# A change to a kernel

A Trainium2 kernel in raw Bass. Each change is traced through the code before it is run; then its result is given, and at the end why.

## The inputs

From the reference program:

~~~python
kernel_name = 'mk_flamingo_gated_d2_seqx_r8_3b70f5'
~~~

The reference program's inputs, by name, type and shape:

~~~text
x: float32 [32, 128, 128]
ctx_1024: float32 [32, 128, 128]
g_xattn: float32 [2]
g_ffn: float32 [2]
L0_xattn_ifgate_w: float32 [16, 384]
L0_xattn_ifgate_b: float32 [16]
L0_xattn_outnorm_w: float32 [128]
L0_ffn_W1: float32 [512, 128]
L0_ffn_b1: float32 [512]
L0_ffn_W2: float32 [128, 512]
L0_ffn_b2: float32 [128]
L1_ffn_gate_weight: float32 [8, 128]
L1_ffn_w1: float32 [8, 512, 128]
L1_ffn_b1: float32 [8, 512]
L1_ffn_w2: float32 [8, 128, 512]
L1_ffn_b2: float32 [8, 128]
~~~

## The kernel

This version passes the check below. Parts that the changes do not touch are left out, as marked.

~~~python
from contextlib import ExitStack
import concourse.bass as bass
import concourse.mybir as mybir
F32 = mybir.dt.float32
BF16 = mybir.dt.bfloat16
I32 = mybir.dt.int32
U32 = mybir.dt.uint32
ALU = mybir.AluOpType
ACT = mybir.ActivationFunctionType
AX = mybir.AxisListType.X
P = 128
B = 32
D = 128
NH, DH = 8, 16
HID = 512
NC = HID // P
E = 8
G4 = B // 4
TOK = B * P
KTH = 4 * 128 * 6
MAGIC = 12582912.0
BIG = 1e30
LN_EPS, NORM_EPS, BACKEND_EPS = 1e-5, 1e-6, 5e-5
GATE_CAP = 15.0
VW = DH + 1
RC = 32
NRC = P // RC
SHIFT = [31] + [29 - 2 * n for n in range(15)] + [0]
ROUNDS = len(SHIFT)
RW = P + 1
def program(nc, x, ctx_, g_x, g_f, if_w, if_b, on_w, a_w1, a_b1, a_w2, a_b2, gate_w, m_w1, m_b1, m_w2, m_b2, out):
    with ExitStack() as stack:
        def sb(name, shape, dt=F32):
            return stack.enter_context(nc.sbuf_tensor(name, shape, dt))
        def sem(name):
            return stack.enter_context(nc.semaphore(name))
        def dram(name, shape, dt):
            return nc.dram_tensor(name, shape, dt)
        xs = sb("xs", [P, B, D])
        cs = sb("cs", [P, B, D])
        xn_w1 = sb("xn_w1", [P, B * D])
        kT_w2 = sb("kT_w2", [P, B * D])
        A = sb("A", [P, 16384])
        Bm = sb("Bm", [P, 14848])
        slab = sb("slab", [P, 2048])
        slab2 = sb("slab2", [P, 512])
        PS = stack.enter_context(nc.psum_tensor("PS", [P, 8, 512], F32))
# ... lines 48 to 146 left out
        eT = sb("eT", [P, 2, B])
        aa_tmp = Bm[:, 10752:14848].rearrange("p (b d) -> p b d", b=B)
        wraw = slab[:, 0:1024].rearrange("p (s c) -> p s c", s=2)
        wcp = slab[:, 1024:2048].rearrange("p (s c) -> p s c", s=2)
        lg = A[:, 15360:15616].rearrange("p (b e) -> p b e", b=B)
        gts = A[:, 15616:15872].rearrange("p (b e) -> p b e", b=B)
        gtT = A[0:32, 15872:16128].rearrange("p (s t) -> p s t", s=2)
        sel = sb("sel", [P, 16])
        seli = sb("seli", [P, 16], U32)
        key, flip, top, step = (seli[:, k:k + 1] for k in range(4))
        cand, digit = seli[:, 4:7], seli[:, 8:11]
        ykept = Bm[:, 0:4096].rearrange("p (e c) -> p e c", e=E)
        gbias = Bm[:, 4096:8192]
        d_dram = dram("d_scratch", (B, P, P), F32).ap()
        r_dram = dram("r_scratch", (B, RW, RW), F32).ap()
        k_dram = dram("k_scratch", (B, P, P), BF16).ap()
        S = {n: sem(n) for n in (
            "pool_step", "dve_step", "act_step",
            "consts_made", "small_in", "b2_in", "small_turned", "small_kept", "tg_in_ready", "tg_ready",
            "csq_done", "bn_done", "ln_sqrt", "ln_done", "q_turned", "c_turned", "q_kept", "k_kept",
            "gates_summed", "gates_biased", "gates_capped", "nlf_ready", "cumsum_done", "a_ready", "a_turned",
            "m_ready", "m_turned", "m_tok_ready", "expnm_ready", "parts_ready", "mblk_ready", "vaug_ready",
# ... lines 169 to 176 left out
            "raw_turned", "raw_kept", "w_split",
            "x4_turned", "x4_kept", "x4_split", "logits_done", "count_ready", "count_all", "gates_ready", "late_added", "bias_added", "gb_kept",
            "gt_turned", "gt_kept", "gb_done", "gb_added", "h_ready", "h_gelu", "h_high", "h_low_even", "h_low_odd", "y_ready",
            "y_added", "stored")}
        x_in = [sem(f"x_in{c}") for c in range(4)]
        ctx_in = [sem(f"ctx_in{c}") for c in range(4)]
        d_in = [sem(f"d_in{c}") for c in range(2)]
        raw_in = [sem(f"raw_in{c}") for c in range(2)]
        def bank(n, a=0, b=512):
            return PS[:, n, a:b]
        def bankb(n):
            return PS[:, n, 0:256].bitcast(BF16)
        def g4(ap, g):
            return ap[:, 4 * g:4 * g + 4]
        def four(ap):
            return ap.rearrange("p (k t) -> p k t", k=4)
        def rep(ap, n):
            return ap.unsqueeze(1).to_broadcast([ap.shape[0], n, ap.shape[1]])
        def heads(m):
            return oall[:, bass.ds(m * 4, 4), :].rearrange("p b (h w) -> p (b h) w", h=NH)
        def last(ap, n):
            return ap.unsqueeze(2).to_broadcast([ap.shape[0], ap.shape[1], n])
        def raw_load(pool, n):
            if n < E:
                dst, src = four(wraw[:, n % 2, :]), m_w1[n].rearrange("(c p) d -> p c d", c=NC)
            else:
                dst, src = wraw[:, n % 2, :], m_w2[n - E]
            pool.dma_start(dst, src).then_inc(raw_in[n % 2], 16)
        def steps_out(sp, c):
            sp.wait_ge(S["k_cut"], c + 1)
            for q in range(4):
                sp.dma_start(k_dram[:, RC * c + 8 * q:RC * c + 8 * q + 8], ch_d[32 * q:32 * q + 32]).then_inc(S["k_out"], 16)
            sp.wait_ge(S["k_out"], 64 * (c + 1))
            sp.dma_start(kb[0:B, RC * c:RC * c + RC], k_dram[:, RC * c:RC * c + RC]).then_inc(S["k_in"], 16)
        def back_steps(dve, link, c):
# ... lines 212 to 215 left out
            dve.tensor_tensor(ch_g, r9[:, 0:8, 0:P], r9[:, 0:8, 1:RW], ALU.is_le)
            dve.tensor_tensor(ch_m, r9[:, 1:9, 0:P], ch_m, ALU.is_ge).then_inc(S["left_ready"], 1)
            dve.wait_ge(S["k_made"], c + 1)
            fl = lambda v: v.rearrange("p r j -> p (r j)")
# ... lines 220 to 226 left out
        def _(sp):
# ... lines 228 to 232 left out
            for c in range(4):
                sp.dma_start(xs[:, 8 * c:8 * c + 8], x[8 * c:8 * c + 8].rearrange("b t d -> t b d")).then_inc(x_in[c], 16)
                sp.dma_start(cs[:, 8 * c:8 * c + 8], ctx_[8 * c:8 * c + 8].rearrange("b t d -> t b d")).then_inc(ctx_in[c], 16)
                if c == 0:
# ... lines 237 to 250 left out
            for c in range(NRC):
                sp.wait_ge(S["row_done"], RC * (c + 1))
                lo = 0 if c == 0 else 1
                sp.dma_start(r_dram[:, RC * c + lo:RC * c + RC + 1], rring[0:B, c % 2, lo:RC + 1]).then_inc(S["r_out"], 16)
                if c + 2 < NRC:
                    sp.dma_start(dring[0:B, c % 2], d_dram[:, RC * (c + 2):RC * (c + 3)]).then_inc(d_in[c % 2], 16)
                sp.wait_ge(S["r_out"], 16 * (c + 1))
                if c >= 1:
                    sp.wait_ge(S["left_ready"], c)
                for q in range(4):
                    rows = r_dram[:, RC * c + 8 * q:RC * c + 8 * q + 9]
                    sp.dma_start(r9[32 * q:32 * q + 32], rows).then_inc(S["r9_in"], 16)
                if c >= 1:
                    steps_out(sp, c - 1)
            steps_out(sp, NRC - 1)
            for blk in range(2):
                sp.wait_ge(S["bias_added"], blk + 1)
                sp.dma_start(out[4 * blk:4 * blk + 4].rearrange("b t d -> t b d"), g4(xs, blk)).then_inc(S["stored"], 16)
            with sp.Fori(2, G4) as blk:
                sp.wait_ge(S["y_added"], blk * E + (E + 2))
                sp.dma_start(out[bass.ds(blk * 4, 4)].rearrange("b t d -> t b d"),
                             xs[:, bass.ds(blk * 4, 4)]).then_inc(S["stored"], 16)
            sp.wait_ge(S["stored"], 16 * G4)
        @block.gpsimd
        def _(pool):
            steps = [0]
            def link(ins):
                steps[0] += 1
                ins.then_inc(S["pool_step"], 1)
                pool.wait_ge(S["pool_step"], steps[0])
# ... lines 281 to 293 left out
            pool.affine_select(out=identb[:], in_=identb[:], compare_op=ALU.not_equal, fill=1.0, base=0, pattern=line, channel_multiplier=-1)
            pool.affine_select(out=tri[:], in_=tri[:], compare_op=ALU.is_ge, fill=0.0, base=0, pattern=line, channel_multiplier=-1)
            pool.affine_select(out=neg[:], in_=neg[:], compare_op=ALU.is_ge, fill=-BIG, base=0, pattern=line, channel_multiplier=-1).then_inc(S["consts_made"], 1)
            for c in range(4):
                pool.wait_ge(ctx_in[c], 16)
# ... lines 299 to 303 left out
            def slot_keys(g, k):
                pool.wait_ge(S["sc_ready"], g * 8 + (2 * k + 2))
                pool.tensor_copy(kslot[:, k % 2, :], kT[:, bass.ds(g * 512 + k * P, P)]).then_inc(S["kslot_ready"], 1)
            def squares(m):
                pool.wait_ge(S["o_kept"], m * 8 + 10)
                o3 = heads(m)[:, :, 0:DH]
                pool.tensor_tensor(osq[:, bass.ds(m * 512, 512)].rearrange("p (m w) -> p m w", w=DH), o3, o3, ALU.mult).then_inc(S["osq_done"], 1)
            def chain(ins, m, i):
                ins.then_inc(S["onto_step"], 1)
                pool.wait_ge(S["onto_step"], m * 3 + i)
            def normed(m):
                pool.wait_ge(S["osum_done"], m + 1)
                t = osq[:, bass.ds(m * 512, 512)]
                f = fin[:, 1, bass.ds(m * 32, 32)]
                chain(pool.tensor_tensor(f, f, mhalf[:], ALU.pow), m, 1)
                chain(pool.tensor_tensor(t.rearrange("p (m w) -> p m w", w=DH), heads(m)[:, :, 0:DH], last(f, DH), ALU.mult), m, 2)
            def onto(m):
                t4 = four(osq[:, bass.ds(m * 512, 512)])
                chain(pool.tensor_tensor(t4, t4, rep(onw_b[:], 4), ALU.mult), m, 3)
                row = xs[:, bass.ds(m * 4, 4), :]
                pool.tensor_tensor(row, row, t4, ALU.add).then_inc(S["x2_ready"], 1)
            for g in range(G4):
                slot_keys(g, 0)
# ... lines 327 to 336 left out
            pool.wait_ge(S["ln_done"], 2 * G4)
            pool.tensor_tensor(xs[:], xs[:], rep(ab2_b[:], B), ALU.add).then_inc(S["b2_added"], 1)
            raw_load(pool, 0)
            raw_load(pool, 1)
            pool.wait_ge(S["dsum_done"], G4)
            for n in range(2 * E):
                wh, wl = (w1h, w1l) if n < E else (w2h, w2l)
                pool.wait_ge(S["raw_kept"], n + 1)
                if n + 2 < 2 * E:
# ... lines 346 to 350 left out
            link(pool.memset(scanmask[:, :, 0:1], 0.0))
            for c in range(NRC):
                pool.wait_ge(S["left_ready"], c + 1)
                link(pool.tensor_tensor(ch_k, rep(iota2[:], 8), ch_g, ALU.subtract))
                pool.tensor_tensor(ch_k, ch_k, ch_m, ALU.mult).then_inc(S["k_made"], 1)
            def low(blk, e, c):
                pool.wait_ge(S["h_high"], blk * (E * NC) + (e * NC + c + 1))
                pool.tensor_tensor(hl[:, e % 2, c, :], hf[:, c, :], hh[:, e % 2, c, :], ALU.subtract)\
                    .then_inc(S["h_low_even" if c % 2 == 0 else "h_low_odd"], 1)
            for e in range(E):
                for c in range(NC):
                    low(0, e, c)
            with pool.Fori(1, G4) as blk:
                for e in range(E):
                    for c in range(0, NC, 2):
                        low(blk, e, c)
        @block.scalar
        def _(act):
            steps = [0]
            def link(ins):
                steps[0] += 1
                ins.then_inc(S["act_step"], 1)
                act.wait_ge(S["act_step"], steps[0])
            def ln(n):
                for h in range(2):
                    act.wait_ge(S["bn_done"], 2 * n + h + 1)
                    act.activation(lnt[:, 5, 16 * h:16 * h + 16], lnt[:, 4, 16 * h:16 * h + 16], ACT.Sqrt, bias=cst[:, 0:1]).then_inc(S["ln_sqrt"], 1)
            act.sem_inc(S["exp_done"], 2)
            act.sem_inc(S["o_kept"], 2)
            act.sem_inc(S["h_gelu"], 4)
            act.wait_ge(S["tg_in_ready"], 1)
            act.activation(tg[:], tgr[:], ACT.Tanh).then_inc(S["tg_ready"], 1)
# ... lines 383 to 386 left out
            for g in range(G4):
                act.wait_ge(S["c_turned"], g + 1)
                act.activation(kT[:, 512 * g:512 * g + 512], bank(2 + g % 2), ACT.Copy).then_inc(S["k_kept"], 1)
            act.wait_ge(S["gates_biased"], 1)
            act.activation(pre, pre, ACT.Tanh, scale=1.0 / GATE_CAP).then_inc(S["gates_capped"], 1)
# ... lines 392 to 399 left out
            with act.Fori(0, G4) as g:
                def keep(m):
                    act.wait_ge(S["av_done"], g * 8 + (m + 3))
                    o = 2 * VW * (m % 2)
                    own = PS[:, 6 + m % 2, o:o + 4 * 7 * VW].rearrange("p (j w) -> p j w", j=4)[:, :, 0:VW]
                    act.activation(oall[:, bass.ds(g * 4 + m // 2, 1), 4 * VW * (m % 2):4 * VW * (m % 2) + 4 * VW]
                                   .rearrange("p b (j w) -> p (b j) w", j=4), own, ACT.Copy).then_inc(S["o_kept"], 1)
                for k in range(4):
                    for half in range(2):
# ... lines 409 to 424 left out
            for n in range(2):
                act.wait_ge(S["wq_turned"], n + 1)
                dst = w1q if n == 0 else w2q.rearrange("p c d -> p (c d)")
                act.activation(dst, bankb(5 + n), ACT.Copy).then_inc(S["wq_kept"], 1)
            for nb in range(G4):
                act.wait_ge(S["xq_turned"], nb + 1)
                act.activation(xqT[:, 512 * nb:512 * nb + 512], bankb(nb % 2), ACT.Copy).then_inc(S["xqT_kept"], 1)
                for c in range(NC):
                    act.wait_ge(S["ffn1_done"], NC * nb + c + 1)
# ... lines 434 to 440 left out
            for g in range(G4 + 1):
                if g < G4:
                    act.wait_ge(S["x3T_turned"], g + 1)
                    if g >= 2:
                        act.wait_ge(S["dsum_done"], g - 1)
                    act.activation(xT2[:, g % 2, :], bank(g % 2), ACT.Copy, scale=-2.0)
                    act.activation(xTsq[:, g % 2, :], bank(g % 2), ACT.Square).then_inc(S["x3T_kept"], 1)
                if g >= 1:
                    act.wait_ge(S["dsq_ready"], g)
                    act.activation(g4(dist, g - 1), g4(dsq, g - 1), ACT.Sqrt).then_inc(S["dist_ready"], 1)
            for n in range(2 * E):
                if n >= 2:
                    act.wait_ge(S["w_split"], n - 1)
                act.wait_ge(S["raw_turned"], n + 1)
                act.activation(wcp[:, n % 2, :], bank(4 + n % 2), ACT.Copy).then_inc(S["raw_kept"], 1)
            ln(3)
            for g in range(G4):
                act.wait_ge(S["x4_turned"], g + 1)
                if g >= 2:
                    act.wait_ge(S["logits_done"], g - 1)
                    act.wait_ge(S["x4_split"], g - 1)
                act.activation(x4f[:, g % 2, :], bank(g % 2), ACT.Copy).then_inc(S["x4_kept"], 1)
            def gelu(blk, e):
                for c in range(NC):
                    act.wait_ge(S["h_ready"], blk * (E * NC) + (e * NC + c + 1))
                    act.wait_ge(S["h_low_even" if c % 2 == 0 else "h_low_odd"], blk * (2 * E) + (2 * e + c // 2 + 1))
                    b1 = small_t[:, 48 + e * NC + c:49 + e * NC + c]
                    act.activation(hf[:, c, :], bank(c), ACT.Gelu_apprx_tanh, bias=b1).then_inc(S["h_gelu"], 1)
            def keep_y(e):
                act.wait_ge(S["y_ready"], e + 3)
                act.activation(ykept[:, e, :], bank(4 + e % 2), ACT.Copy).then_inc(S["y_added"], 1)
            gelu(0, 0)
            for e in range(1, E):
                gelu(0, e)
                keep_y(e - 1)
            gelu(1, 0)
            keep_y(E - 1)
            for e in range(1, E + 2):
                if e - 1 < G4:
                    act.wait_ge(S["gt_turned"], e)
                    act.activation(gtT[:, (e - 1) % 2, :], PS[0:32, 6, 0:P], ACT.Copy).then_inc(S["gt_kept"], 1)
                if e >= 2:
                    act.wait_ge(S["gb_done"], e - 1)
                    act.activation(gbias[:, 512 * (e - 2):512 * (e - 1)], bank(7), ACT.Copy).then_inc(S["gb_kept"], 1)
                if e < E:
                    gelu(1, e)
            with act.Fori(2, G4) as blk:
                for e in range(E):
                    gelu(blk, e)
        @block.vector
        def _(dve):
            steps = [0]
            def link(ins):
                steps[0] += 1
                ins.then_inc(S["dve_step"], 1)
                dve.wait_ge(S["dve_step"], steps[0])
            def ts(out, a, s1, s2, op0, op1=ALU.bypass):
                return dve.tensor_scalar(out, a, s1, s2, op0, op1)
            def ln_stats(n, h):
                w = slice(16 * h, 16 * h + 16)
                t = lambda k: lnt[:, k, w]
                dve.tensor_tensor(t(0), bns[:, w, 1], bns[:, w, 4], ALU.add)
                dve.tensor_tensor(t(1), bns[:, w, 1], bns[:, w, 4], ALU.subtract)
                link(dve.tensor_tensor(t(2), bns[:, w, 2], bns[:, w, 5], ALU.add))
                ts(t(3), t(0), 0.5, None, ALU.mult)
                link(dve.tensor_tensor(t(6), t(1), t(1), ALU.mult))
                link(ts(t(6), t(6), 0.25, None, ALU.mult))
                dve.scalar_tensor_tensor(out=t(4), in0=t(2), scalar=1.0 / D, in1=t(6), op0=ALU.mult, op1=ALU.add).then_inc(S["bn_done"], 1)
            def ln_scales(n, h):
                w = slice(16 * h, 16 * h + 16)
                dve.wait_ge(S["ln_sqrt"], 2 * n + h + 1)
                link(dve.reciprocal(lnt[:, 7, w], lnt[:, 5, w]))
            def ln_apply(h, src, dst):
                for b in range(16 * h, 16 * h + 16):
                    ins = ts(dst[:, b, :], src[:, b, :], lnt[:, 3, b:b + 1], lnt[:, 7, b:b + 1], ALU.subtract, ALU.mult)
                    if b % 4 == 3:
                        ins.then_inc(S["ln_done"], 1)
            def ln(n, src, dst, src_ready=None):
                for h in range(2):
                    for b in range(16 * h, 16 * h + 16):
                        if src_ready is not None:
                            src_ready(b)
                        ins = dve.bn_stats(bns[:, b, :], src[:, b, :])
                    link(ins)
                    ln_stats(n, h)
                for h in range(2):
                    ln_scales(n, h)
                    ln_apply(h, src, dst)
            def spread(n):
                dve.wait_ge(S["mm_turned"], n + 1)
                link(dve.tensor_reduce(gq[0:2, 0:1], PS[0:2, 7, 0:P], AX, ALU.max))
                ts(gq[0:2, 2:4], identf[0:2, 0:2], gq[0:2, 0:1], None, ALU.mult).then_inc(S["mm_global"], 1)
                dve.wait_ge(S["mm_spread"], n + 1)
                link(dve.tensor_copy(mm[:, 2:4], bank(7, P, P + 2)))
            def affine(o):
                q = lambda k: qs[:, o + k:o + k + 1]
                link(dve.tensor_tensor(q(0), mm[:, 2:3], mm[:, 3:4], ALU.add))
                link(ts(q(1), q(0), 1.0 / 255.0, 1e-8, ALU.mult, ALU.max))
                link(dve.reciprocal(q(0), q(1)))
                link(ts(q(2), q(0), mm[:, 3:4], MAGIC, ALU.mult, ALU.add))
                link(ts(q(2), q(2), MAGIC, -128.0, ALU.subtract, ALU.add))
                link(ts(q(2), q(2), -128.0, 127.0, ALU.max, ALU.min))
                ts(q(3), q(2), -1.0, MAGIC + 127.0, ALU.mult, ALU.add)
                link(ts(q(2), q(2), -1.0, MAGIC - 128.0, ALU.mult, ALU.add))
            dve.sem_inc(S["prod_done"], 2)
            dve.sem_inc(S["y_added"], 2)
            dve.sem_inc(S["h_low_odd"], 2)
# ... lines 548 to 572 left out
            def x_here(b):
                if b % 8 == 0:
                    dve.wait_ge(x_in[b // 8], 16)
# ... lines 576 to 597 left out
            arep = A[:, 12288:13312].rearrange("p (b r h) -> p b r h", b=B, r=4)
            dve.tensor_copy(arep, a_tok.unsqueeze(2).to_broadcast([P, B, 4, NH])).then_inc(S["a_ready"], 1)
            for j in range(2):
                dve.wait_ge(S["a_turned"], j + 1)
# ... lines 602 to 622 left out
            def weights_of(g, k, half):
                u = g * 8 + (2 * k + half)
                dve.wait_ge(S["exp_done"], u + 3)
                dve.wait_ge(S["sc_ready"], u + 5)
                dve.wait_ge(S["av_done"], u + 1)
                dve.tensor_tensor(smat[:, half, :].rearrange("p (j c) -> p j c", j=2),
                                  decay[:, half, :].rearrange("p (j c) -> p j c", j=2),
                                  PS[:, 2 + 2 * half:4 + 2 * half, 0:256], ALU.mult).then_inc(S["prod_done"], 1)
            def slot_queries(g, k):
                dve.wait_ge(S["sc_ready"], g * 8 + (2 * k + 2))
                for r in range(2):
                    ins = ts(qslot[:, k % 2, r], qT[:, bass.ds(g * 512 + k * P, P)], pm[:, r:r + 1], None, ALU.mult)
                ins.then_inc(S["qslot_ready"], 1)
            def divisors(m):
                f = lambda k: fin[:, k, bass.ds(m * 32, 32)]
                dve.wait_ge(S["o_kept"], m * 8 + 10)
                s3 = heads(m)[:, :, DH:VW]
                chain(dve.scalar_tensor_tensor(out=f(0).unsqueeze(2), in0=s3, scalar=-1.0, in1=s3, op0=ALU.mult, op1=ALU.max), m, 1)
                chain(dve.scalar_tensor_tensor(out=f(0), in0=f(0), scalar=4 * BACKEND_EPS,
                                              in1=expnm[:].rearrange("p b h -> p (b h)")[:, bass.ds(m * 32, 32)],
                                              op0=ALU.add, op1=ALU.max), m, 2)
                dve.scalar_tensor_tensor(out=f(2), in0=f(0), scalar=NORM_EPS, in1=f(0), op0=ALU.mult, op1=ALU.mult)
            def mean_squares(m):
                f = lambda k: fin[:, k, bass.ds(m * 32, 32)]
                dve.wait_ge(S["osq_done"], m + 1)
                chain(dve.tensor_reduce(f(1), osq[:, bass.ds(m * 512, 512)].rearrange("p (m w) -> p m w", w=DH), AX, ALU.add), m, 3)
                dve.scalar_tensor_tensor(out=f(1), in0=f(1), scalar=1.0 / DH, in1=f(2), op0=ALU.mult, op1=ALU.add).then_inc(S["osum_done"], 1)
            def x_stats(m):
                dve.wait_ge(S["x2_ready"], m + 1)
                for k in range(4):
                    dve.bn_stats(bns[:].rearrange("p b s -> p (b s)")[:, bass.ds(m * 24 + 6 * k, 6)],
                                 xs[:].rearrange("p b d -> p (b d)")[:, bass.ds(m * 512 + P * k, P)])
            def x_range(m, w):
                op = ALU.max if w == 0 else ALU.min
                return dve.tensor_reduce(hmm[:, w, bass.ds(m * 4, 4)], xs[:, bass.ds(m * 4, 4), :], AX, op)
            def chain(ins, m, i):
                ins.then_inc(S["norm_step"], 1)
                dve.wait_ge(S["norm_step"], m * 3 + i)
# ... lines 661 to 665 left out
            def group(g, norm=True, stats=True, more=True):
# ... lines 667 to 678 left out
                if not norm:
                    dve.wait_ge(S["w_scaled"], 1)
                    link(ts(wtmp, wtmp, MAGIC - 127.0, MAGIC + 127.0, ALU.max, ALU.min))
                    ts(wqb, wtmp, MAGIC, None, ALU.subtract).then_inc(S["wq_ready"], 1)
                weights_of(g, 2, 0)
                slot_queries(g, 3)
# ... lines 685 to 713 left out
            link(dve.tensor_tensor(four(t), four(t), rep(onw_b[:], 4), ALU.mult))
            dve.tensor_tensor(g4(xs, m), g4(xs, m), four(t), ALU.add).then_inc(S["x2_ready"], 1)
            ln_stats(1, 0)
            x_stats(m)
# ... lines 718 to 731 left out
            link(dve.tensor_tensor(qs[:, 12:13], qs[:, affine_x + 1:affine_x + 2], qs[:, 0:1], ALU.mult))
            dve.tensor_tensor(ab2_b[:], ab2_b[:], tg[:, 2:3].to_broadcast([P, D]), ALU.mult).then_inc(S["scale_ready"], 1)
            dve.wait_ge(S["wq_turned"], 2)
            ln_apply(1, xs, xn)
            for c in range(4):
                v = xn_w1[:, 1024 * c:1024 * c + 1024]
                dve.wait_ge(S["x_scaled"], c + 1)
                link(ts(v, v, qs[:, affine_x + 2:affine_x + 3], qs[:, affine_x + 3:affine_x + 4], ALU.max, ALU.min))
                ts(xq[:, 1024 * c:1024 * c + 1024], v, MAGIC, None, ALU.subtract).then_inc(S["xq_ready"], 1)
            for nb in range(G4):
                dve.wait_ge(S["gelu_done"], NC * (nb + 1))
# ... lines 743 to 747 left out
            link(dve.tensor_reduce(mm[:, 4:5], hmm[:, 1, :], AX, ALU.min))
            ts(mm[:, 1:2], mm[:, 4:5], -1.0, None, ALU.mult).then_inc(S["mm_ready"], 1)
            spread(2)
            affine_h = 24
# ... lines 752 to 755 left out
            def add2(nb):
                dve.wait_ge(S["ffn2_done"], nb + 1)
                dve.scalar_tensor_tensor(out=g4(xs, nb), in0=four(bank(nb % 2)), scalar=qs[:, 13:14], in1=g4(xs, nb),
                                         op0=ALU.mult, op1=ALU.add).then_inc(S["ffn2_added"], 1)
            dve.wait_ge(S["b2_added"], 1)
            for nb in range(G4):
                v = hid[:, :, 512 * nb:512 * nb + 512]
                dve.wait_ge(S["h_scaled"], nb + 1)
                link(ts(v, v, qs[:, affine_h + 2:affine_h + 3], qs[:, affine_h + 3:affine_h + 4], ALU.max, ALU.min))
                ts(hq[:, :, 512 * nb:512 * nb + 512], v, MAGIC, None, ALU.subtract).then_inc(S["hq_ready"], 1)
                if nb >= 1:
                    add2(nb - 1)
# ... lines 768 to 793 left out
            for i in reversed(range(P)):
                if i % RC == RC - 1:
                    dve.wait_ge(S["k_in"], 16 * NRC)
                dve.scalar_tensor_tensor(out=rowm[:], in0=iota2[0:B], scalar=ee[:, i + 1:i + 2], in1=kb[0:B, i, :],
                                         op0=ALU.is_le, op1=ALU.mult, accum_out=ee[:, i:i + 1]).then_inc(S["track_done"], 1)
                dve.wait_ge(S["track_done"], P - i)
            dve.wait_ge(S["e_turned"], 1)
            link(dve.tensor_copy(eT[:], bank(0, 0, 2 * B).rearrange("p (w b) -> p w b", w=2)))
            for g in range(G4):
                for b in range(4 * g, 4 * g + 4):
                    ins = ts(pathm[:, b, :], iota2[:], eT[:, 1, b:b + 1], None, ALU.is_le)
                link(ins)
                for b in range(4 * g, 4 * g + 4):
                    ins = dve.scalar_tensor_tensor(out=path[:, b, :], in0=iota2[:], scalar=eT[:, 0, b:b + 1], in1=pathm[:, b, :],
                                                   op0=ALU.is_ge, op1=ALU.mult)
                ins.then_inc(S["path_ready"], 1)
            for g in range(G4):
                dve.wait_ge(S["expanded"], g + 1)
                dve.scalar_tensor_tensor(out=g4(xs, g), in0=four(bank(1 + g % 2)), scalar=tg[:, 1:2], in1=g4(xs, g),
                                         op0=ALU.mult, op1=ALU.add).then_inc(S["expanded_added"], 1)
            dve.wait_ge(S["expanded_added"], G4)
            ln(3, xs, x4)
            for g in range(G4):
                dve.wait_ge(S["x4_kept"], g + 1)
                w = slice(512 * g, 512 * g + 512)
                link(dve.tensor_copy(x4h[:, w], x4f[:, g % 2, :]))
                dve.tensor_tensor(x4l[:, w], x4f[:, g % 2, :], x4h[:, w], ALU.subtract).then_inc(S["x4_split"], 1)
            dve.wait_ge(S["logits_done"], G4)
            lgf = lg.rearrange("p b e -> p (b e)")
            link(dve.tensor_copy(lgf, bank(2, 0, B * E)))
            dve.memset(key, 0)
            dve.memset(flip, 0xFFFFFFFF)
            dve.memset(top, 1 << 31)
            for k in range(3):
                dve.memset(digit[:, k:k + 1], k + 1)
            link(dve.memset(cand, 0))
            def count(k):
                return dve.tensor_scalar(selw[:, k, :], lgf, cand[:, k:k + 1].bitcast(F32), None, ALU.is_lt, ALU.add, accum_out=sel[:, k:k + 1])
            def round_start(n):
                if n == 0:
                    count(0).then_inc(S["count_ready"], 1)
                    return
                w = 1 if n == ROUNDS - 1 else 3
                link(dve.scalar_tensor_tensor(out=cand[:, 0:w], in0=digit[:, 0:w], scalar=SHIFT[n], in1=key.to_broadcast([P, w]),
                                              op0=ALU.logical_shift_left, op1=ALU.bitwise_or))
                link(dve.tensor_tensor(cand[:, 0:w], cand[:, 0:w], flip.to_broadcast([P, w]), ALU.bitwise_xor))
                for k in range(w):
                    ins = count(k)
                ins.then_inc(S["count_ready"], 1)
            def round_end(n):
                dve.wait_ge(S["count_all"], n + 1)
                if n == 0:
                    link(ts(sel[:, 4:5], bank(7, 0, 1), KTH - 1.0, None, ALU.is_le))
                    dve.copy_predicated(key, sel[:, 4:5].bitcast(U32), top)
                    link(dve.copy_predicated(flip, sel[:, 4:5].bitcast(U32), top))
                    return
                w = 1 if n == ROUNDS - 1 else 3
                link(dve.tensor_scalar(sel[:, 8:8 + w], bank(7, 0, w), KTH - 1.0, None, ALU.is_le, ALU.add, accum_out=sel[:, 4:5]))
                link(ts(step, sel[:, 4:5], float(1 << SHIFT[n]), None, ALU.mult))
                link(dve.tensor_tensor(key, key, step, ALU.bitwise_or))
            def gates():
                link(dve.tensor_tensor(cand[:, 0:1], key, flip, ALU.bitwise_xor))
                link(dve.scalar_tensor_tensor(out=gts, in0=lg, scalar=cand[:, 0:1].bitcast(F32), in1=lg, op0=ALU.is_ge, op1=ALU.mult))
                ts(gts, gts, tg[:, 3:4], None, ALU.mult).then_inc(S["gates_ready"], 1)
            def parts(blk, e):
                for c in range(NC):
                    dve.wait_ge(S["h_gelu"], blk * (E * NC) + (e * NC + c + 5))
                    if c == 0:
                        dve.wait_ge(S["y_ready"], blk * E + (e + 1))
                    dve.tensor_copy(hh[:, e % 2, c, :], hf[:, c, :]).then_inc(S["h_high"], 1)
                    if isinstance(blk, int) and blk == 0:
                        m = e * NC + c
                        if m % 2:
                            round_end(m // 2)
                            round_start(m // 2 + 1)
                    if not (isinstance(blk, int) and blk == 0) and c % 2:
                        dve.wait_ge(S["h_high"], blk * (E * NC) + (e * NC + c + 1))
                        dve.tensor_tensor(hl[:, e % 2, c, :], hf[:, c, :], hh[:, e % 2, c, :], ALU.subtract).then_inc(S["h_low_odd"], 1)
            def gated_sum(blk, e):
                dve.wait_ge(S["y_ready"], blk * E + (e + 3))
                dve.wait_ge(S["y_added"], blk * E + (e + 2))
                for k in range(4):
                    row = xs[:].rearrange("p b d -> p (b d)")[:, bass.ds(blk * 512 + k * P, P)]
                    gate = gts.rearrange("p b e -> p (b e)")[:, bass.ds(blk * (4 * E) + (k * E + e), 1)]
                    ins = dve.scalar_tensor_tensor(out=row, in0=bank(4 + e % 2, P * k, P * k + P), scalar=gate, in1=row,
                                                   op0=ALU.mult, op1=ALU.add)
                ins.then_inc(S["y_added"], 1)
            def late_sum(e):
                for k in range(4):
                    if e:
                        dve.wait_ge(S["late_added"], 4 * (e - 1) + k + 1)
                    dve.scalar_tensor_tensor(out=xs[:, k, :], in0=ykept[:, e, P * k:P * k + P], scalar=gts[:, k, e:e + 1], in1=xs[:, k, :],
                                             op0=ALU.mult, op1=ALU.add).then_inc(S["late_added"], 1)
            def bias_sum(blk):
                rows = slice(512 * blk, 512 * blk + 512) if isinstance(blk, int) else bass.ds(blk * 512, 512)
                row = xs[:].rearrange("p b d -> p (b d)")[:, rows]
                return dve.tensor_tensor(row, row, gbias[:, rows], ALU.add)
            round_start(0)
            for e in range(E):
                parts(0, e)
            round_end(ROUNDS - 1)
            gates()
            dve.wait_ge(S["gates_ready"], 1)
            dve.wait_ge(S["y_added"], E + 2)
            parts(1, 0)
            for e in range(1, E):
                late_sum(e - 1)
                parts(1, e)
                gated_sum(1, e - 1)
            late_sum(E - 1)
            parts(2, 0)
            gated_sum(1, E - 1)
            dve.wait_ge(S["gb_kept"], G4)
            dve.wait_ge(S["late_added"], 4 * E)
            dve.wait_ge(S["y_added"], 2 * E + 2)
            bias_sum(0).then_inc(S["bias_added"], 1)
            bias_sum(1).then_inc(S["bias_added"], 1)
            with dve.Fori(2, G4 - 1) as blk:
                bias_sum(blk).then_inc(S["bias_added"], 1)
                dve.wait_ge(S["bias_added"], blk + 1)
                for e in range(1, E):
                    parts(blk, e)
                    gated_sum(blk, e - 1)
                parts(blk + 1, 0)
                gated_sum(blk, E - 1)
            bias_sum(G4 - 1).then_inc(S["bias_added"], 1)
            dve.wait_ge(S["bias_added"], G4)
            for e in range(1, E):
                parts(G4 - 1, e)
                gated_sum(G4 - 1, e - 1)
            gated_sum(G4 - 1, E - 1)
        @block.tensor
        def _(pe):
            def spread(n):
                pe.wait_ge(S["mm_ready"], n + 1)
                pe.transpose(PS[0:2, 7, 0:P], mm[:, 0:2], identf[:]).then_inc(S["mm_turned"], 1)
                pe.wait_ge(S["mm_global"], n + 1)
                pe.matmul(bank(7, P, P + 2), ones[0:2, :], gq[0:2, 2:4], start=True, stop=True).then_inc(S["mm_spread"], 1)
            pe.sem_inc(S["sc_ready"], 4)
            pe.sem_inc(S["av_done"], 2)
            pe.sem_inc(S["y_ready"], 2)
            pe.wait_ge(S["consts_made"], 1)
            pe.wait_ge(S["small_in"], 16 * 9)
# ... lines 937 to 982 left out
                def weigh(k, half):
                    u = g * 8 + (2 * k + half)
                    pe.wait_ge(S["prod_done"], u + 3)
                    pe.wait_ge(S["o_kept"], u + 1)
                    for j in range(4):
                        v6 = vaug[:, bass.ds(g * 4 + k, 1), 2 * VW * half:2 * VW * half + 6 * VW].rearrange("p b w -> p (b w)")
                        ins = pe.matmul(bank(6 + half, 6 * VW * j, 6 * VW * (j + 1)), smat[:, half, P * j:P * j + P], v6, start=True, stop=True)
                    ins.then_inc(S["av_done"], 1)
# ... lines 991 to 1098 left out
            pe.wait_ge(S["x4_split"], G4)
            pe.wait_ge(S["w_split"], 2 * E)
            def hidden(blk, e):
                xw = slice(512 * blk, 512 * blk + 512) if isinstance(blk, int) else bass.ds(blk * 512, 512)
                for c in range(NC):
                    pe.wait_ge(S["h_gelu"], blk * (E * NC) + (e * NC + c + 1))
                    pe.matmul(bank(c), w1h[:, e, c, :], x4h[:, xw], start=True, stop=False)
                    pe.matmul(bank(c), w1h[:, e, c, :], x4l[:, xw], start=False, stop=False)
                    pe.matmul(bank(c), w1l[:, e, c, :], x4h[:, xw], start=False, stop=True).then_inc(S["h_ready"], 1)
                    if isinstance(blk, int) and blk == 0 and c % 2 == 1:
                        counts(2 * e + c // 2)
            def outputs(blk, e):
                pe.wait_ge(S["y_added"], blk * E + (e + 1))
                for c in range(NC):
                    pe.wait_ge(S["h_low_even" if c % 2 == 0 else "h_low_odd"], blk * (2 * E) + (2 * e + c // 2 + 3))
                    for k in range(4):
                        o = bank(4 + e % 2, P * k, P * k + P)
                        t = slice(P * k, P * k + P)
                        pe.matmul(o, hh[:, e % 2, c, t], w2h[:, e, c, :], start=(c == 0 and k == 0), stop=False, skip_group_check=True)
                        pe.matmul(o, hh[:, e % 2, c, t], w2l[:, e, c, :], start=False, stop=False, skip_group_check=True)
                        ins = pe.matmul(o, hl[:, e % 2, c, t], w2h[:, e, c, :], start=False, stop=(c == NC - 1), skip_group_check=True)
                ins.then_inc(S["y_ready"], 1)
            def counts(n):
                w = 1 if n in (0, ROUNDS - 1) else 3
                pe.wait_ge(S["count_ready"], n + 1)
                pe.matmul(bank(7, 0, w), ones[:], sel[:, 0:w], start=True, stop=True).then_inc(S["count_all"], 1)
            def gated_bias(e):
                if e - 1 < G4:
                    if e >= 2:
                        pe.wait_ge(S["gt_kept"], e - 1)
                    pe.transpose(PS[0:32, 6, 0:P], gts[:, 4 * e - 4:4 * e, :].rearrange("p b e -> p (b e)"), identf[:]).then_inc(S["gt_turned"], 1)
                if e >= 2:
                    if e >= 3:
                        pe.wait_ge(S["gb_kept"], e - 2)
                    pe.matmul(bank(7), gtT[:, (e - 2) % 2, :], b2blk[:].rearrange("p k d -> p (k d)"), start=True, stop=True).then_inc(S["gb_done"], 1)
            hidden(0, 0)
            for e in range(1, E):
                hidden(0, e)
                outputs(0, e - 1)
            counts(ROUNDS - 1)
            hidden(1, 0)
            outputs(0, E - 1)
            pe.wait_ge(S["gates_ready"], 1)
            pe.wait_ge(S["b2_in"], 64)
            for e in range(1, E + 2):
                gated_bias(e)
                if e < E:
                    hidden(1, e)
                    outputs(1, e - 1)
            hidden(2, 0)
            outputs(1, E - 1)
            with pe.Fori(2, G4 - 1) as blk:
                for e in range(1, E):
                    hidden(blk, e)
                    outputs(blk, e - 1)
                hidden(blk + 1, 0)
                outputs(blk, E - 1)
            for e in range(1, E):
                hidden(G4 - 1, e)
                outputs(G4 - 1, e - 1)
            outputs(G4 - 1, E - 1)
_INS = ['x', 'ctx_1024', 'g_xattn', 'g_ffn', 'L0_xattn_ifgate_w', 'L0_xattn_ifgate_b', 'L0_xattn_outnorm_w', 'L0_ffn_W1',
        'L0_ffn_b1', 'L0_ffn_W2', 'L0_ffn_b2', 'L1_ffn_gate_weight', 'L1_ffn_w1', 'L1_ffn_b1', 'L1_ffn_w2', 'L1_ffn_b2']
_OUTS = [((32, 128, 128), 'float32')]
def kernel(**inputs):
    import numpy as _np
    import concourse.bacc as _bacc
    from concourse import mybir as _mybir
    from concourse.bass_utils import run_bass_kernel_spmd as _run
    nc = _bacc.Bacc("TRN2", target_bir_lowering=False, num_devices=1)
    arrays, args = {}, []
    for name in _INS:
        a = _np.ascontiguousarray(inputs[name])
        arrays[f"in_{name}_dram"] = a
        args.append(nc.dram_tensor(f"in_{name}_dram", a.shape, _mybir.dt.from_np(a.dtype), kind="ExternalInput").ap())
    for i, (shape, dtype) in enumerate(_OUTS):
        dt = _mybir.dt.from_np(_np.dtype(dtype))
        args.append(nc.dram_tensor(f"out_{i}_dram", shape, dt, kind="ExternalOutput").ap())
    program(nc, *args)
    r = _run(nc, [arrays], core_ids=[0])
    got = tuple(r.results[0][f"out_{i}_dram"] for i in range(len(_OUTS)))
    return got[0]
~~~

## The check

Each version is built for the chip and then run in the instruction-level simulator with its race detector on. The run must end, and the outputs must be finite and agree with the reference within bounds. A version can fail by a data race, a semaphore race, a deadlock, NaN or inf, wrong values, a read of memory that it has not written, or a refusal by the build. The simulator fills memory that was never written with NaN and refuses most reads of bytes that still belong to an earlier tile.

## Change 1, to the kernel above

~~~diff
--- before.py
+++ after.py
@@ -27,6 +27,7 @@
 NRC = P // RC
 SHIFT = [31] + [29 - 2 * n for n in range(15)] + [0]
 ROUNDS = len(SHIFT)
+NS = 2
 RW = P + 1
 def program(nc, x, ctx_, g_x, g_f, if_w, if_b, on_w, a_w1, a_b1, a_w2, a_b2, gate_w, m_w1, m_b1, m_w2, m_b2, out):
     with ExitStack() as stack:
@@ -153,10 +154,10 @@
         gtT = A[0:32, 15872:16128].rearrange("p (s t) -> p s t", s=2)
         sel = sb("sel", [P, 16])
         seli = sb("seli", [P, 16], U32)
-        key, flip, top, step = (seli[:, k:k + 1] for k in range(4))
+        key, ones32, step = (seli[:, k:k + 1] for k in range(3))
         cand, digit = seli[:, 4:7], seli[:, 8:11]
-        ykept = Bm[:, 0:4096].rearrange("p (e c) -> p e c", e=E)
-        gbias = Bm[:, 4096:8192]
+        ykept = Bm[:, 0:NS * 4096]
+        gbias = Bm[:, NS * 4096:(NS + 1) * 4096]
         d_dram = dram("d_scratch", (B, P, P), F32).ap()
         r_dram = dram("r_scratch", (B, RW, RW), F32).ap()
         k_dram = dram("k_scratch", (B, P, P), BF16).ap()
@@ -263,10 +264,10 @@
                 if c >= 1:
                     steps_out(sp, c - 1)
             steps_out(sp, NRC - 1)
-            for blk in range(2):
+            for blk in range(2 * NS):
                 sp.wait_ge(S["bias_added"], blk + 1)
                 sp.dma_start(out[4 * blk:4 * blk + 4].rearrange("b t d -> t b d"), g4(xs, blk)).then_inc(S["stored"], 16)
-            with sp.Fori(2, G4) as blk:
+            with sp.Fori(2 * NS, G4) as blk:
                 sp.wait_ge(S["y_added"], blk * E + (E + 2))
                 sp.dma_start(out[bass.ds(blk * 4, 4)].rearrange("b t d -> t b d"),
                              xs[:, bass.ds(blk * 4, 4)]).then_inc(S["stored"], 16)
@@ -357,10 +358,11 @@
                 pool.wait_ge(S["h_high"], blk * (E * NC) + (e * NC + c + 1))
                 pool.tensor_tensor(hl[:, e % 2, c, :], hf[:, c, :], hh[:, e % 2, c, :], ALU.subtract)\
                     .then_inc(S["h_low_even" if c % 2 == 0 else "h_low_odd"], 1)
-            for e in range(E):
-                for c in range(NC):
-                    low(0, e, c)
-            with pool.Fori(1, G4) as blk:
+            with pool.Fori(0, NS) as blk:
+                for e in range(E):
+                    for c in range(NC):
+                        low(blk, e, c)
+            with pool.Fori(NS, G4) as blk:
                 for e in range(E):
                     for c in range(0, NC, 2):
                         low(blk, e, c)
@@ -466,15 +468,16 @@
                     act.wait_ge(S["h_low_even" if c % 2 == 0 else "h_low_odd"], blk * (2 * E) + (2 * e + c // 2 + 1))
                     b1 = small_t[:, 48 + e * NC + c:49 + e * NC + c]
                     act.activation(hf[:, c, :], bank(c), ACT.Gelu_apprx_tanh, bias=b1).then_inc(S["h_gelu"], 1)
-            def keep_y(e):
-                act.wait_ge(S["y_ready"], e + 3)
-                act.activation(ykept[:, e, :], bank(4 + e % 2), ACT.Copy).then_inc(S["y_added"], 1)
+            def keep_y(blk, e):
+                act.wait_ge(S["y_ready"], blk * E + (e + 3))
+                act.activation(ykept[:, bass.ds(blk * (512 * E) + e * 512, 512)], bank(4 + e % 2), ACT.Copy).then_inc(S["y_added"], 1)
             gelu(0, 0)
-            for e in range(1, E):
-                gelu(0, e)
-                keep_y(e - 1)
-            gelu(1, 0)
-            keep_y(E - 1)
+            with act.Fori(0, NS) as blk:
+                for e in range(1, E):
+                    gelu(blk, e)
+                    keep_y(blk, e - 1)
+                gelu(blk + 1, 0)
+                keep_y(blk, E - 1)
             for e in range(1, E + 2):
                 if e - 1 < G4:
                     act.wait_ge(S["gt_turned"], e)
@@ -483,8 +486,8 @@
                     act.wait_ge(S["gb_done"], e - 1)
                     act.activation(gbias[:, 512 * (e - 2):512 * (e - 1)], bank(7), ACT.Copy).then_inc(S["gb_kept"], 1)
                 if e < E:
-                    gelu(1, e)
-            with act.Fori(2, G4) as blk:
+                    gelu(NS, e)
+            with act.Fori(NS + 1, G4) as blk:
                 for e in range(E):
                     gelu(blk, e)
         @block.vector
@@ -822,53 +825,48 @@
             lgf = lg.rearrange("p b e -> p (b e)")
             link(dve.tensor_copy(lgf, bank(2, 0, B * E)))
             dve.memset(key, 0)
-            dve.memset(flip, 0xFFFFFFFF)
-            dve.memset(top, 1 << 31)
+            dve.memset(ones32, 0xFFFFFFFF)
             for k in range(3):
                 dve.memset(digit[:, k:k + 1], k + 1)
             link(dve.memset(cand, 0))
             def count(k):
                 return dve.tensor_scalar(selw[:, k, :], lgf, cand[:, k:k + 1].bitcast(F32), None, ALU.is_lt, ALU.add, accum_out=sel[:, k:k + 1])
             def round_start(n):
-                if n == 0:
-                    count(0).then_inc(S["count_ready"], 1)
-                    return
-                w = 1 if n == ROUNDS - 1 else 3
-                link(dve.scalar_tensor_tensor(out=cand[:, 0:w], in0=digit[:, 0:w], scalar=SHIFT[n], in1=key.to_broadcast([P, w]),
-                                              op0=ALU.logical_shift_left, op1=ALU.bitwise_or))
-                link(dve.tensor_tensor(cand[:, 0:w], cand[:, 0:w], flip.to_broadcast([P, w]), ALU.bitwise_xor))
+                w = 3 if 0 < n < ROUNDS - 1 else 1
+                if n:
+                    link(dve.scalar_tensor_tensor(out=cand[:, 0:w], in0=digit[:, 0:w], scalar=SHIFT[n], in1=key.to_broadcast([P, w]),
+                                                  op0=ALU.logical_shift_left, op1=ALU.bitwise_xor))
                 for k in range(w):
                     ins = count(k)
                 ins.then_inc(S["count_ready"], 1)
             def round_end(n):
                 dve.wait_ge(S["count_all"], n + 1)
                 if n == 0:
-                    link(ts(sel[:, 4:5], bank(7, 0, 1), KTH - 1.0, None, ALU.is_le))
-                    dve.copy_predicated(key, sel[:, 4:5].bitcast(U32), top)
-                    link(dve.copy_predicated(flip, sel[:, 4:5].bitcast(U32), top))
+                    link(ts(sel[:, 4:5], bank(7, 0, 1), KTH - 1.0, None, ALU.is_gt))
+                    link(dve.copy_predicated(key, sel[:, 4:5].bitcast(U32), ones32))
                     return
                 w = 1 if n == ROUNDS - 1 else 3
                 link(dve.tensor_scalar(sel[:, 8:8 + w], bank(7, 0, w), KTH - 1.0, None, ALU.is_le, ALU.add, accum_out=sel[:, 4:5]))
                 link(ts(step, sel[:, 4:5], float(1 << SHIFT[n]), None, ALU.mult))
-                link(dve.tensor_tensor(key, key, step, ALU.bitwise_or))
+                link(dve.tensor_tensor(key, key, step, ALU.bitwise_xor))
             def gates():
-                link(dve.tensor_tensor(cand[:, 0:1], key, flip, ALU.bitwise_xor))
-                link(dve.scalar_tensor_tensor(out=gts, in0=lg, scalar=cand[:, 0:1].bitcast(F32), in1=lg, op0=ALU.is_ge, op1=ALU.mult))
+                link(dve.scalar_tensor_tensor(out=gts, in0=lg, scalar=key.bitcast(F32), in1=lg, op0=ALU.is_ge, op1=ALU.mult))
                 ts(gts, gts, tg[:, 3:4], None, ALU.mult).then_inc(S["gates_ready"], 1)
             def parts(blk, e):
+                search = isinstance(blk, int) and blk < NS
                 for c in range(NC):
                     dve.wait_ge(S["h_gelu"], blk * (E * NC) + (e * NC + c + 5))
                     if c == 0:
                         dve.wait_ge(S["y_ready"], blk * E + (e + 1))
                     dve.tensor_copy(hh[:, e % 2, c, :], hf[:, c, :]).then_inc(S["h_high"], 1)
-                    if isinstance(blk, int) and blk == 0:
-                        m = e * NC + c
-                        if m % 2:
-                            round_end(m // 2)
-                            round_start(m // 2 + 1)
-                    if not (isinstance(blk, int) and blk == 0) and c % 2:
+                    if e == 0 and not search and c == 1:
+                        dve.wait_ge(S["h_gelu"], blk * (E * NC) + (NC + 4))
+                    if not search and c % 2:
                         dve.wait_ge(S["h_high"], blk * (E * NC) + (e * NC + c + 1))
                         dve.tensor_tensor(hl[:, e % 2, c, :], hf[:, c, :], hh[:, e % 2, c, :], ALU.subtract).then_inc(S["h_low_odd"], 1)
+                if search:
+                    round_end(blk * E + e)
+                    round_start(blk * E + e + 1)
             def gated_sum(blk, e):
                 dve.wait_ge(S["y_ready"], blk * E + (e + 3))
                 dve.wait_ge(S["y_added"], blk * E + (e + 2))
@@ -878,37 +876,41 @@
                     ins = dve.scalar_tensor_tensor(out=row, in0=bank(4 + e % 2, P * k, P * k + P), scalar=gate, in1=row,
                                                    op0=ALU.mult, op1=ALU.add)
                 ins.then_inc(S["y_added"], 1)
-            def late_sum(e):
+            def late_sum(blk, e):
                 for k in range(4):
                     if e:
-                        dve.wait_ge(S["late_added"], 4 * (e - 1) + k + 1)
-                    dve.scalar_tensor_tensor(out=xs[:, k, :], in0=ykept[:, e, P * k:P * k + P], scalar=gts[:, k, e:e + 1], in1=xs[:, k, :],
+                        dve.wait_ge(S["late_added"], blk * (4 * E) + (4 * (e - 1) + k + 1 - 4 * E * NS))
+                    row = xs[:].rearrange("p b d -> p (b d)")[:, bass.ds(blk * 512 + (k * P - 512 * NS), P)]
+                    gate = gts.rearrange("p b e -> p (b e)")[:, bass.ds(blk * (4 * E) + (k * E + e - 4 * E * NS), 1)]
+                    kept = ykept[:, bass.ds(blk * (512 * E) + (e * 512 + k * P - 512 * E * NS), P)]
+                    dve.scalar_tensor_tensor(out=row, in0=kept, scalar=gate, in1=row,
                                              op0=ALU.mult, op1=ALU.add).then_inc(S["late_added"], 1)
             def bias_sum(blk):
                 rows = slice(512 * blk, 512 * blk + 512) if isinstance(blk, int) else bass.ds(blk * 512, 512)
                 row = xs[:].rearrange("p b d -> p (b d)")[:, rows]
                 return dve.tensor_tensor(row, row, gbias[:, rows], ALU.add)
             round_start(0)
-            for e in range(E):
-                parts(0, e)
+            for blk in range(NS):
+                for e in range(E):
+                    parts(blk, e)
+            parts(NS, 0)
             round_end(ROUNDS - 1)
             gates()
             dve.wait_ge(S["gates_ready"], 1)
-            dve.wait_ge(S["y_added"], E + 2)
-            parts(1, 0)
-            for e in range(1, E):
-                late_sum(e - 1)
-                parts(1, e)
-                gated_sum(1, e - 1)
-            late_sum(E - 1)
-            parts(2, 0)
-            gated_sum(1, E - 1)
+            with dve.Fori(NS, 2 * NS) as blk:
+                for e in range(1, E):
+                    late_sum(blk, e - 1)
+                    parts(blk, e)
+                    gated_sum(blk, e - 1)
+                late_sum(blk, E - 1)
+                parts(blk + 1, 0)
+                gated_sum(blk, E - 1)
             dve.wait_ge(S["gb_kept"], G4)
-            dve.wait_ge(S["late_added"], 4 * E)
-            dve.wait_ge(S["y_added"], 2 * E + 2)
-            bias_sum(0).then_inc(S["bias_added"], 1)
-            bias_sum(1).then_inc(S["bias_added"], 1)
-            with dve.Fori(2, G4 - 1) as blk:
+            dve.wait_ge(S["late_added"], 4 * E * NS)
+            dve.wait_ge(S["y_added"], 2 * NS * E + 2)
+            for blk in range(2 * NS):
+                bias_sum(blk).then_inc(S["bias_added"], 1)
+            with dve.Fori(2 * NS, G4 - 1) as blk:
                 bias_sum(blk).then_inc(S["bias_added"], 1)
                 dve.wait_ge(S["bias_added"], blk + 1)
                 for e in range(1, E):
@@ -1105,8 +1107,8 @@
                     pe.matmul(bank(c), w1h[:, e, c, :], x4h[:, xw], start=True, stop=False)
                     pe.matmul(bank(c), w1h[:, e, c, :], x4l[:, xw], start=False, stop=False)
                     pe.matmul(bank(c), w1l[:, e, c, :], x4h[:, xw], start=False, stop=True).then_inc(S["h_ready"], 1)
-                    if isinstance(blk, int) and blk == 0 and c % 2 == 1:
-                        counts(2 * e + c // 2)
+                    if isinstance(blk, int) and c == 1 and blk * E + e < ROUNDS:
+                        counts(blk * E + e)
             def outputs(blk, e):
                 pe.wait_ge(S["y_added"], blk * E + (e + 1))
                 for c in range(NC):
@@ -1132,22 +1134,22 @@
                         pe.wait_ge(S["gb_kept"], e - 2)
                     pe.matmul(bank(7), gtT[:, (e - 2) % 2, :], b2blk[:].rearrange("p k d -> p (k d)"), start=True, stop=True).then_inc(S["gb_done"], 1)
             hidden(0, 0)
-            for e in range(1, E):
-                hidden(0, e)
-                outputs(0, e - 1)
-            counts(ROUNDS - 1)
-            hidden(1, 0)
-            outputs(0, E - 1)
+            for blk in range(NS):
+                for e in range(1, E):
+                    hidden(blk, e)
+                    outputs(blk, e - 1)
+                hidden(blk + 1, 0)
+                outputs(blk, E - 1)
             pe.wait_ge(S["gates_ready"], 1)
             pe.wait_ge(S["b2_in"], 64)
             for e in range(1, E + 2):
                 gated_bias(e)
                 if e < E:
-                    hidden(1, e)
-                    outputs(1, e - 1)
-            hidden(2, 0)
-            outputs(1, E - 1)
-            with pe.Fori(2, G4 - 1) as blk:
+                    hidden(NS, e)
+                    outputs(NS, e - 1)
+            hidden(NS + 1, 0)
+            outputs(NS, E - 1)
+            with pe.Fori(NS + 1, G4 - 1) as blk:
                 for e in range(1, E):
                     hidden(blk, e)
                     outputs(blk, e - 1)
~~~

### Trace

1. The diff, in order.
   - Constant `NS = 2`.
   - `seli` columns: `key` 0, `ones32` 1, `step` 2. `flip` and `top` are gone.
   - `ykept` becomes Bm[0:8192] and `gbias` becomes Bm[8192:12288].
   - SP stores 4 blocks statically on `bias_added`, then loops over 4..7 on `y_added`.
   - Pool subtracts all four chunks for blocks 0 and 1, then the even ones for 2..7.
   - Act keeps y for blocks 0 and 1 in a loop. The gate-bias copies move to block 2, and the last loop starts at 3.
   - DVE: the search uses xor, with one round per expert. There is a new `h_gelu` wait. `late_sum` and the gated sums run in `Fori(2, 4)`, four bias sums follow, then `Fori(4, 7)`.
   - PE: `counts(blk * E + e)` follows c == 1, the preamble covers two blocks, and the last loop is `Fori(3, 7)`.

2. Search arithmetic. Round 0 counts `lg < 0.0`. Formerly, with count <= 3071, key and flip both became 0x80000000, so a candidate was `d << s`. Otherwise key stayed 0 and flip all ones, giving `~(d << s)`. Now `is_gt` writes all ones to key in the other case, so the candidate `(d << s) ^ key` is `d << s` or `~(d << s)`. The step bits are disjoint from earlier ones, so `key ^ step` sets them on the positive side and clears them on the negative side. After 17 rounds key equals the old `key ^ flip`, and `gates()` reads it directly. The candidates are bit-identical.

3. Operands of the search. `ones32` is memset before `link(dve.memset(cand, 0))`, well before round 0 ends. Columns 0..2 do not meet 4:7 or 8:11. Shift followed by xor keeps both ops bitwise, as shift followed by or did. The float predicate viewed as U32 is 0 or the nonzero pattern of 1.0.

4. Do round numbers match on PE and DVE? PE: hidden(0,0..7) gives 0..7, hidden(1,0..7) gives 8..15, hidden(2,0) is called with integer 2 and gives 16; hidden(2,1) would be 17, excluded by `< ROUNDS`. DVE: parts(0,0) ends round 0 and starts 1; parts(1,7) ends 15 and starts 16; after `parts(NS, 0)` comes `round_end(16)`. Widths are 1 for n = 0 and 16, and 3 otherwise, on both sides.

5. Can this cycle? hidden(0,1) c=1 waits `count_ready` >= 2, posted at the end of parts(0,0). That needs gelu(0,0) and counts(0), both earlier on PE. Middle trip: hidden(1,0) c=1 waits `count_ready` >= 9, from the end of parts(0,7), which needs gelu(0,7) and `y_ready` >= 8, so outputs(0,5). PE issued outputs(0,6) before hidden(1,0). Last: hidden(2,0) waits 17, posted after parts(1,7), needing outputs(1,5). All of these precede on PE. Bank 7 is rewritten only after a `count_ready` that follows the linked read.

6. Act's keep loop. keep_y(0,0) waits `y_ready` >= 3, which is seed 2 plus outputs(0,0). keep_y(1,7) waits 18, which is 2 plus 16. outputs(0,2) into bank 4 waits `y_added` >= 3, so keep_y(0,0) has emptied it. outputs(2,0) waits 17, so keep_y(1,6) is done; outputs(2,1) waits 18. Every bank reuse is covered.

7. Two engines increment `y_added`. DVE's first is gated_sum(2,0), after `y_added` >= 18, which requires all 16 Act copies. DVE's increments therefore cannot stand in for Act's.

8. `h_low_odd` passes from Pool to DVE at block 2. Pool gives 32 over blocks 0 and 1, so the value is 34 with the seed. Could DVE's first increment in parts(2,0), c=1, precede Pool's for (1,7,3)? Its ordinary `h_gelu` wait is 64+1+5 = 70, meaning gelu(2,0,1), which waited only `h_low_odd` >= 33. That would leave the question open, but the new wait is 64+4+4 = 72, so gelu(2,0,3) is done, and that one waited `h_low_odd` >= 32+2 = 34. Pool is finished by then.

9. Does the added wait cycle? gelu(2,0,3) needs hidden(2,0) c=3, past counts(16), whose count was started at the end of parts(1,7). For block 3 it needs `h_low_odd` >= 50, given by DVE's own (2,7,3) before parts(3,0), and hidden(3,0), which follows outputs(2,6). outputs(2,6) needs `y_added` >= 23, gated_sum(2,4), already issued. Act reaches gelu(3,0) after the ninth gate-bias step, which PE issues before hidden(3,0). Blocks 4..7 have the same form.

10. The removed `dve.wait_ge(S["y_added"], E + 2)`: what orders ykept before late_sum? parts(2,0) waits `y_ready` >= 17, so outputs(1,6), which waited `y_added` >= 15, thus 13 copies, through (1,4). Block 0's eight are inside. Block 1's are read in trip blk = 3, after gated_sum(2,0) waited for 18. This chain covers both.

11. late_sum indices. blk=2, e=0, k=0: row 1024-1024 = 0, gate 64-64 = 0, kept 8192-8192 = 0. blk=3, e=7, k=3: row 1536+384-1024 = 896, gate 96+31-64 = 63, kept 12288+3584+384-8192 = 8064, ending at 8192. The wait at blk=2, e=1, k=0 is 64+1-64 = 1; at blk=3, e=1, k=0 it is 33, after block 2's 32. The total is 64 = 4*E*NS. The constants are negative but every value is nonnegative; whether the builder objects to a negative addend is not shown.

12. Bias and stores. The three waits are `gb_kept` 8, `late_added` 64, and `y_added` 34 = 2+16+16. Four bias sums follow, then bias_sum(4) in the loop with a wait of 5. parts(4,0) was done in trip blk = 3, so the loop's experts 1..7 follow on. SP's wait for block 4 is 42 = 2+40, after its biased row's gated sums. The stores number 4+4 = 8, matching `16 * G4`.

13. Gate bias in block 2. PE waits `gates_ready` after outputs(1,7). DVE gets there through parts(2,0), needing outputs(1,6) and counts(16), both earlier. Act pairs gated_bias(e) with gelu(2,e) in PE's order. Bank 7 is free: round 16 was read before gates.

14. hh and hl slots. DVE's write of hl[0,1] for (2,0) follows `y_ready` >= 17, so outputs(1,6), the last reader. Pool's block 0 and 1 writes each follow `h_high`, itself behind that `y_ready` wait.

15. Space. Bm holds 14848 columns and the end is 12288, so bounds hold. Which tenants of Bm[8192:12288] remain live, and where `selw`, `hf`, `hh`, `hl` and x4h/x4l lie, is in the lines left out. The printed `aa_tmp` starts at 10752, but no printed expert-phase line uses it. No fault can be derived.

16. Weighing. No printed line yields a cycle, race or wrong index. The riskiest new access is the odd-chunk handover, closed by `dve.wait_ge(S["h_gelu"], blk * (E * NC) + (NC + 4))`; late reads of ykept are closed by the chain through outputs(1,6) and, for block 1's, by gated_sum(2,0)'s wait for 18. The remaining doubt is the unseen Bm layout and negative constants in register expressions. The forecast is a pass.

Verdict before the run: it passes the check (chance of passing: 83 in 100).

### Result

The version passed the check.

## Why change 1 passed

A near version failed with a semaphore race:

~~~text
SemaphoreRace: Activation (I-1373) waits for semaphore $209 h_low_odd >= 34, which can be met by Pool (I-595) (incremented it to 34) and also by DVE (I-4115) (incremented it to 35): on hardware the wait may pass after either.
~~~

From that version to this one:

~~~diff
--- before.py
+++ after.py
@@ -860,4 +860,6 @@
                         dve.wait_ge(S["y_ready"], blk * E + (e + 1))
                     dve.tensor_copy(hh[:, e % 2, c, :], hf[:, c, :]).then_inc(S["h_high"], 1)
+                    if e == 0 and not search and c == 1:
+                        dve.wait_ge(S["h_gelu"], blk * (E * NC) + (NC + 4))
                     if not search and c % 2:
                         dve.wait_ge(S["h_high"], blk * (E * NC) + (e * NC + c + 1))
~~~

The weak place is the handover of `h_low_odd` from Pool to DVE at block 2. Seed 2 plus Pool's 32 increments gives 34. `gelu(2, 0)` at c=3 waits for exactly 34, so that Pool has read `hf[:, 3, :]` for (1,7) before Act overwrites it.

DVE's first increment is in `parts(2, 0)` at c=1. Its ordinary wait there is `h_gelu` >= 70, which proves only `gelu(2, 0)` c=1, and that needed just 33. The near version lacked anything more, so DVE could increment while Pool's last was outstanding. The message says this: Act's wait for 34 can be met by Pool (to 34) or by DVE (to 35). The engines, the semaphore and the values fit those instructions; the code printed here does not show the ids.

The added wait is 64+8 = 72. It holds DVE until `gelu(2, 0)` c=3 has completed, past its wait for 34, so Pool's last increment always comes first.

The earlier kernel handed over at block 1. There `dve.wait_ge(S["y_added"], E + 2)` needed `keep_y(E - 1)`, which Act issues after all of `gelu(1, 0)`. The change removes that wait.

The deciding rule, from the message, is that an increment which a wait does not count, but which could meet it in place of one that it counts, must be ordered after that wait or after the increments it counts; the counts come from the code.

On a chip. No chip run of this version is shown, and a pass in the simulator leaves that open.

The trace in hindsight. The forecast was right. Step 8 decided it: 70 proves only (2,0,1) with its wait for 33, while 72 proves (2,0,3) with its wait for 34. Recounting also gives `count_ready` 9 and 17, `y_added` 18, 34 and 42, and the kept slice 8064 to 8192. Step 10 treated the removed `y_added` wait only as a guard of `ykept`; it had also ordered the handover, which step 8 covers by the new line. Steps 11 and 15 left open negative constants in index expressions and the unseen tenants of `Bm`. The result settles the first for this build, and shows that no `Bm` overlap upset this simulated run.

To carry over. When the increments of one semaphore pass from one engine to another and a wait is removed or the handover moves, find the waiter of the old engine's final value and check that the new engine's first increment is ordered after that value is reached; a removed wait may have given this order besides its evident job.
